# Gated cross-attention block followed by a routed, gated expert update

A Trainium2 kernel in raw Bass, and a series of changes to it. Each change is traced through the code, then its result is given.

The kernel works on 64 units of 256 columns, eight per batch, with two batches of `x` resident in `X`. Each engine walks the same `TICKS`, and the numbers in `SLOTS` and `ENDS` fix where each step of a unit stands in that engine's queue; a unit takes 16 slots. For each unit the tensor engine makes scores, ScalarE the exponentials in `P`, VectorE block transposes into `T`, and `move` carries `T` by 16 DMAs into `PT` for the product with the values. Columns of `T` and `PT` from 20 on carry updated columns of `X`, `HLAG` units later, to the router product in `PR`, and after eight units a batch is routed, scaled, mixed and stored. Semaphore counts are the only order between engines.

## The inputs

The reference program's inputs, by name, type and shape:

~~~text
x: float32 [8, 512, 2048]
ctx_4096: float32 [8, 512, 2048]
mask_Bx1x4096_ff1: float32 [8, 1, 2048]
g_xattn: float32 [1]
g_ffn: float32 [1]
L0_xattn_Wq: float32 [256, 512]
L0_xattn_bq: float32 [256]
L0_xattn_Wk: float32 [256, 512]
L0_xattn_bk: float32 [256]
L0_xattn_Wv: float32 [256, 512]
L0_xattn_bv: float32 [256]
L0_xattn_Wo: float32 [512, 256]
L0_xattn_bo: float32 [512]
L0_ffn_router_weight: float32 [64, 2048]
L0_ffn_router_bias: float32 [64]
L0_ffn_expert_bias: float32 [64, 2048]
~~~

## The kernel

This version passes the check below. Parts that the changes do not touch are left out, as marked.

~~~python
from contextlib import ExitStack
import concourse.bass as bass
from concourse import mybir
F32 = mybir.dt.float32
F32R = mybir.dt.float32r
BF16 = mybir.dt.bfloat16
F16 = mybir.dt.float16
ALU = mybir.AluOpType
ACT = mybir.ActivationFunctionType
AX = mybir.AxisListType
NB, D, S = 8, 512, 2048
DT = D // 128
E = 256
H, DH = 8, 32
W = 128
U = 256
NU = S // U
SB = S // 128
NX = 64
EPS = 1e-5
BIG = 1e9
QSCALE = 1.0 / float(DH) ** 0.5
def bf16_parts(v):
    import numpy as np
    parts, rest = [], np.float32(v)
    for _ in range(3):
        bits = np.array([rest], np.float32).view(np.uint32)
        bits = (bits + 0x7FFF + ((bits >> 16) & 1)) & np.uint32(0xFFFF0000)
        p = bits.view(np.float32)[0]
        parts.append(float(p))
        rest = np.float32(rest - p)
    return parts
SLOTS = dict(
    rows=-11.5, z32=-25.5, z_hi=-20, z_lo=-14.75, q=-14.5, q_ev=-5.25, k=-11, k_ev=-7.5,
    c_hi=-16.75, c_lo=-12.25, v=-12.25, v_ev=-5.5, v_gap=-2.75,
    S=-1.25, top=4, exp=3.5, e_gap=0.25, tp=7, td=7.75, mv=7.25, PV=20, on=23.5,
    gelu=22.25, mg=17, ot_hi=23.5, ot_lo=25, WO=29.5, WO_gap=3.25, xt=32.75, x1=34.5, bn2=44,
    hT=32.5, hT_gap=0, ht_hi=33.5, ht_lo=28.25, R=52.25,
    turn=39.25, t_hi=52, t_lo=55, t_R=55.75, t_gap=0.5, late=14.75,
    norm2=29.75, c_base=37.25, L=33.75, LT=34, c_top=39.5, c_exp=39.25, c_w=41.25, c_sc=43.75, wT=39.75, wt_hi=44, wt_lo=45, mix=43, m_gap=0.75,
    sx=47, sx_gap=1.5, x2=46, rl=50.75, rl_gap=0.75,
    x_1=13.25, x_gap=2.25, bn1=74.5, bn1_gap=1.75, norm1=102,
)
ENDS = {
    ("exp", 1): 0, ("tp", 1): 0.25, ("td", 1): 1.25, ("mv", 1): -1.75, ("PV", 1): 3.75, ("on", 1): 5.5,
    ("gelu", 1): 0.5, ("ot_hi", 1): 5.25, ("ot_lo", 1): 3.75, ("WO", 1): -3.5, ("xt", 1): 2.75, ("x1", 1): -4.25,
    ("bn2", 1): -3.75, ("hT", 1): 11.25, ("ht_hi", 1): 6.75, ("ht_lo", 1): 12.25, ("R", 1): -4.75,
    ("gelu", 2): 7.25, ("ot_hi", 2): 8.75, ("ot_lo", 2): 0, ("WO", 2): -9.5, ("xt", 2): -5.75, ("x1", 2): -0.25,
    ("hT", 2): 4.75, ("ht_hi", 2): 14.25, ("ht_lo", 2): 22.75, ("hT", 3): -2, ("ht_hi", 3): 17.75, ("ht_lo", 3): 7.75, ("bn2", 3): 3.5, ("R", 3): 16.5,
}
NRW = 3
G_IDENT, G_HALF = 2, 6
V_SUM, V_PICK, V_SEL, V_ONES3, V_BQ = 2, 3, 3 + NRW, 4 + NRW, 5 + NRW
V_KEEP, V_SW = 4, 7
TA = 1
HLAG = 2
def gated_block_kernel(nc, x, ctx, mask, g_x, g_f, wqT, wkT, wvT, woT, bq, bk, bv, bo, wrT, rb, eb, out):
    with ExitStack() as st:
        def sb(name, shape, dt=F32):
            return st.enter_context(nc.sbuf_tensor(name, shape, dt))
        def pb(name):
            return st.enter_context(nc.psum_tensor(name, [128, 512], F32))
        def sem(name):
            return st.enter_context(nc.semaphore("s_" + name))
        def f32(ap):
            return ap.bitcast(F32)
        TU = NB * NU
        TP = 2 * TU
        NC, NV, NR, NO = 2, 4, 7, 3
        C = SLOTS
        X = [sb(f"X{i}", [128, DT, S]) for i in range(2)]
        wqk_hi = sb("wqk_hi", [128, DT, 2 * E], F32R)
        wqk_lo = sb("wqk_lo", [128, DT, 2 * E], F32R)
        wv_hi = sb("wv_hi", [128, DT, E], F32R)
        wv_lo = sb("wv_lo", [128, DT, E], F32R)
        wo_hi = sb("wo_hi", [128, 2, D], F32R)
        wo_lo = sb("wo_lo", [128, 2, D], F32R)
        wr2 = sb("wr2", [128, SB, 2 * NX], F32R)
        eb2 = sb("eb2", [128, S], F32R)
        z32 = sb("z32", [128, DT, U])
        z_hi = sb("z_hi", [128, DT, U], F32R)
        z_lo = sb("z_lo", [128, DT, U], F32R)
        cx = [sb(f"cx{i}", [128, DT, W]) for i in range(NC)]
        cx_hi = sb("cx_hi", [128, DT, W], F32R)
# ... lines 85 to 87 left out
        P = sb("P", [128, 16, W])
        T = sb("T", [128, 4, 28, 32])
        PT = sb("PT", [128, 4, 28, 32])
        v32 = [sb(f"v32_{i}", [128, E]) for i in range(NV)]
        nmx = [sb(f"nmx{i}", [128, 16]) for i in range(2)]
        den = [sb(f"den{i}", [128, 16]) for i in range(2)]
        rden = sb("rden", [128, 16])
        sel = [sb(f"sel{i}", [128, 4, W], BF16) for i in range(NRW)]
        pick = sb("pick", [128, 1])
# ... lines 97 to 115 left out
        L = sb("L", [128, D])
# ... lines 117 to 123 left out
        sc = sb("sc", [128, DT, 8])
        wt_hi = sb("wt_hi", [128, DT, 128], F32R)
        wt_lo = sb("wt_lo", [128, DT, 128], F32R)
        onef = sb("onef", [128, 128])
        half = sb("half", [128, DT])
# ... lines 129 to 133 left out
        PR = pb("PR")
        BQ, BK, TG, TF, BV, BO = 0, 2, 4, 5, 6, 8
# ... lines 136 to 142 left out
        keep = stage[:, 1, 128:320].bitcast(BF16).rearrange("p (k i) -> p k i", k=3)
        mneg = stage[:, 1, 320:448]
        rows_d = nc.dram_tensor("rows_d", (3, 128, 128), BF16, kind="Internal").ap()
        xv = x.rearrange("b (t p) s -> b t p s", p=128)
        ov = out.rearrange("b (t p) s -> b t p s", p=128)
        cv = ctx.rearrange("b (t p) s -> b p t s", p=128)
        mflat = mask.rearrange("b o s -> (b o) s")
        sm_small, sm_wq, sm_wk, sm_wv, sm_mT, sm_wo = (sem("w_" + n) for n in ("x", "q", "k", "v", "mT", "o"))
        sm_rb, sm_wr, sm_eb, sm_rowsd = (sem("w_" + n) for n in ("rb", "r", "eb", "rows"))
        g_set, v_set, v_w, v_m, a_w, a_tg, pe_set = (sem(n) for n in (
            "g_set", "v_set", "v_w", "v_m", "a_w", "a_tg", "pe_set"))
        x_half = [sem(f"xh{t}") for t in range(DT)]
        x_in = [[sem(f"x{i}_{t}") for t in range(DT)] for i in range(2)]
        cx_in = [sem(f"cx{i}") for i in range(NC)]
        rows_in = [sem(f"rows{i}") for i in range(NRW)]
        mg_in = [sem(f"mg{i}") for i in range(2)]
        out_done = [sem(f"out{t}") for t in range(DT)]
        bn1_v, agg1_v, neg1_v, rstd1_g = (sem(n) for n in ("bn1", "agg1", "neg1", "rstd1"))
        st_a = sem("st")
        z32_g, zhi_a, zlo_g, qk_pe, q_a, k_v = (sem(n) for n in ("z32", "zhi", "zlo", "qk", "q", "k"))
        cxhi_a, cxlo_g, v_pe, v_a = (sem(n) for n in ("cxhi", "cxlo", "vpe", "v"))
        s_pe, nmx_v, exp_a, rden_v, tp_v, td_v, pv_pe, on_v = (sem(n) for n in ("S", "nmx", "exp", "rden", "tp", "td", "PV", "on"))
        pt_in = sem("pt")
        gelu_a, othi_a, otlo_g, wo_pe, xt_v, x1_g = (sem(n) for n in ("gelu", "othi", "otlo", "WO", "xt", "x1"))
        bn2_v, agg2_v, neg2_v, rstd2_g, ht_pe, hthi_a, htlo_v, htlo_g, r_pe = (sem(n) for n in (
            "bn2", "agg2", "neg2", "rstd2", "hT", "hthi", "htlo", "htlo_g", "R"))
        turn_v = sem("turn")
        l_a, lt_pe, dm_v, base_v, gate_v, lg_v, t8_v, neg_v, mr_v, sel_v, ex_a, w2_v, ac_v = (sem(n) for n in (
            "L", "LT", "dm", "base", "gate", "lg", "t8", "neg", "mr", "sel", "ex", "w2", "ac"))
        wm_v, wT_pe, wthi_a, wtlo_v, mix_pe, sx_a, x2_v = (sem(n) for n in (
            "wm", "wT", "wthi", "wtlo", "mix", "sx", "x2"))
        TICKS = range(-32 * 8, 8 * (128 * (NB + 1) + 96))
        TF0 = TU - HLAG
        SPLIT = -48
        LATE_V, LATE_A, NEXT_A, NEXT_V = 50, 24, -40, -49
        REST_V = 128 * (TU - 2) + 8 * 40
        def due(t, lag, slots=16, count=TU):
            n, r = divmod(t - round(8 * lag), round(8 * slots))
            return (n,) if r == 0 and 0 <= n < count else ()
        def end(name, u):
            return C[name] + ENDS.get((name, TU - u), 0)
        def units(t, name, gap=0):
            moved = [TU - back for n, back in ENDS if n == name and t == 128 * (TU - back) + round(8 * (end(n, TU - back) + gap))]
            return sorted(moved + [u for u in due(t, C[name] + gap) if (name, TU - u) not in ENDS])
        def batch(t, lag):
            return due(t, 128 + lag, 128, NB)
        def after(t, lag):
            return due(t, 128 + lag + C["late"], 128, NB - 1) + tuple(b for b in due(t, 128 + lag, 128, NB) if b == NB - 1)
        def o_parts(u):
            return (z_hi[:, 0:2, :], z_hi[:, 2:4, :]) if u == TU - 1 else (ot_hi, ot_lo)
        def x_loaded(b, t):
            return x_in[b % 2][t], 16 * (1 + 4 * (b // 2)) if b % 2 == 0 else 16 * 4 * (b // 2 + 1)
        def blocks(ap):
            return ap.rearrange("p (t a i) -> p a t i", t=DT, a=4)
        def by_block(ap):
            return ap.rearrange("p (a t i) -> p a t i", t=DT, a=4)
        def turned(w):
            return PT[:, :, 20 + 4 * w:24 + 4 * w, :]
        def out_value(b):
            return 16 * 4 * (b + 1)
# ... lines 203 to 205 left out
        def take(key, t, held, freed_by, n):
            at, i, last_reader, k = min(free)
            free.remove((at, i, last_reader, k))
            bank_of[key] = i, last_reader, k
            free.append((t + round(8 * held), i, freed_by, n))
# ... lines 211 to 237 left out
        def bank(kind, n):
            return ring[bank_of[kind, n][0]]
        @block.tensor
        def _(e):
            def keep_on(o, n):
                for _ in range(n):
                    e.matmul(o, wqk_hi[:, 0, 0:128], eb2[:, 0:512], True, True)
# ... lines 245 to 280 left out
            def scores(u):
# ... lines 282 to 293 left out
                for w in range(2):
                    cols = slice(w * W, (w + 1) * W)
                    for m in range(2):
                        for g in range(4):
                            head = slice(32 * g, 32 * g + 32)
                            o = bank("S", 4 * u + g)[:, (2 * m + w) * W:(2 * m + w + 1) * W]
                            last = e.matmul(o, q32[u % 2][head, m, cols], k32[u % 2][head, m, cols], False, w == 1 and m == 1)
                last.then_inc(s_pe, 1)
            def weigh(u):
                _, freed, n = bank_of["PV", u]
# ... lines 304 to 306 left out
                if u == TU - 1:
                    keep_on(bank("PV", u)[:], 2)
                e.wait_ge(pt_in, 256 * (u + 1))
                for w in range(2):
                    p = 2 * u + w
                    for m in range(2):
                        for g in range(4):
                            h = 4 * m + g
                            o = bank("PV", u)[32 * g:32 * g + 32, m * U + w * W:m * U + (w + 1) * W]
                            last = e.matmul(o, v32[p % NV][:, h * DH:(h + 1) * DH], PT[:, :, 4 * g + 2 * m + w, :], True, True)
                last.then_inc(pv_pe, 1)
            def project_out(u, j):
                _, freed, n = bank_of["WO", 2 * u + j]
# ... lines 320 to 354 left out
            def r_mm(u, a):
# ... lines 356 to 366 left out
                e.matmul(PR[:], wr2[:, 2 * c + a, :], ht_hi[a][:], c == 0 and a == 0, False)
                e.matmul(PR[:], wr2[:, 2 * c + a, :], ht_lo[a][:], False, c == NU - 1 and a == 1).then_inc(r_pe, 1)
            def c_turn(b):
                _, freed, k = bank_of["LT", b]
                if freed:
                    e.wait_ge(freed, k)
                if b == NB - 1:
                    keep_on(bank("LT", b)[:], 3)
                e.wait_ge(l_a, b + 1)
                for t in range(DT):
                    last = e.matmul(bank("LT", b)[:, t * NX:(t + 1) * NX], L[:, t * 128:(t + 1) * 128], id2[:], True, True)
                last.then_inc(lt_pe, 1)
            def w_turn(b):
                _, freed, k = bank_of["wT", b]
                if freed:
                    e.wait_ge(freed, k)
                if b == NB - 1:
                    keep_on(bank("wT", b)[:], 20)
                e.wait_ge(w2_v, b + 1)
                for t in range(DT):
                    last = e.transpose(bank("wT", b)[:, t * 128:(t + 1) * 128], w2[:, t, :, :].rearrange("p a x -> p (a x)"), ident[:])
                last.then_inc(wT_pe, 1)
            def mix(b, t, c):
                i = (b * DT + t) * 4 + c
                _, freed, k = bank_of["mix", i]
# ... lines 392 to 400 left out
                e.matmul(bank("mix", i)[:], wt_hi[:, t, :], eb2[:, cols], True, False)
                e.matmul(bank("mix", i)[:], wt_lo[:, t, :], eb2[:, cols], False, True).then_inc(mix_pe, 1)
            for t in TICKS:
                if t == SPLIT:
# ... lines 405 to 421 left out
                for a in range(2):
                    for u in units(t, "hT", C["hT_gap"] * a):
                        if u >= TF0:
                            r_turn(u, a)
                    for u in due(t, C["t_R"] + C["t_gap"] * a, count=TF0):
                        r_mm(u, a)
                    for u in units(t, "R", C["hT_gap"] * a):
                        if u >= TF0:
                            r_mm(u, a)
                for b in after(t, C["LT"]):
                    c_turn(b)
                for b in after(t, C["wT"]):
                    w_turn(b)
                for i in range(16):
                    for b in after(t, C["mix"] + C["m_gap"] * i):
                        mix(b, i // 4, i % 4)
        @block.sync
        def _(e):
            def load_ctx(p):
                b, w = divmod(p, S // W)
                if p >= NC:
                    e.wait_ge(cxlo_g, p - NC + 1)
                e.dma_start(cx[p % NC][:], cv[b][:, :, w * W:(w + 1) * W]).then_inc(cx_in[p % NC], 16)
            def load_weight(u):
                b, c = divmod(u, NU)
                if u >= 2:
                    e.wait_ge(xt_v, 2 * (u - 1))
                e.dma_start(mg[u % 2][:], mflat[b:b + 1, c * U:(c + 1) * U].to_broadcast([128, U])).then_inc(mg_in[u % 2], 16)
            def load_rows(u):
                if u >= NRW:
                    e.wait_ge(s_pe, u - NRW + 1)
                elif u == 0:
                    e.wait_ge(sm_rowsd, 16)
                    e.wait_ge(v_set, V_SEL)
                for g in range(4):
                    e.dma_start(sel[u % NRW][32 * g + 12:32 * g + 15, :, :].rearrange("k (m w) i -> k m (w i)", m=2),
                                rows_d[:, 2 * u:2 * u + 2, :].rearrange("k w i -> k (w i)").unsqueeze(1).to_broadcast(
                                    [3, 2, U])).then_inc(rows_in[u % NRW], 16)
            def move(u):
                e.wait_ge(tp_v, 4 * (u + 1))
                e.wait_ge(td_v, u + 1)
                if u:
                    e.wait_ge(on_v, u)
                if u > HLAG:
                    e.wait_ge(htlo_g, 2 * (u - HLAG))
                n = 28 if u >= HLAG else 20
                if u >= HLAG:
                    e.wait_ge(turn_v, u - HLAG + 1)
                for b in range(4):
                    for a in range(4):
                        e.dma_start(PT[32 * b:32 * b + 32, a, 0:n, :], T[32 * a:32 * a + 32, b, 0:n, :]).then_inc(pt_in, 16)
            def load_x(b, t, c):
                if b >= 2:
                    e.wait_ge(out_done[t], out_value(b - 2))
                e.dma_start(X[b % 2][:, t, c * 512:(c + 1) * 512],
                            xv[b, t, :, c * 512:(c + 1) * 512]).then_inc(x_in[b % 2][t], 16)
            def store(b, t, c):
                e.wait_ge(x2_v, (b * DT + t) * 4 + c + 1)
                e.dma_start(ov[b, t, :, c * 512:(c + 1) * 512], X[b % 2][:, t, c * 512:(c + 1) * 512]).then_inc(out_done[t], 16)
            for t in range(DT):
                e.dma_start(X[0][:, t, 0:1024], xv[0, t, :, 0:1024]).then_inc(x_half[t], 16)
                e.dma_start(X[0][:, t, 1024:S], xv[0, t, :, 1024:S]).then_inc(x_in[0][t], 16)
# ... lines 484 to 494 left out
            e.dma_start(wost, woT.rearrange("(k p) n -> p k n", p=128)).then_inc(sm_wo, 16)
            e.dma_start(rbb[:], rb[None, :].to_broadcast([128, NX])).then_inc(sm_rb, 16)
            e.dma_start(wrst, wrT.rearrange("(k p) n -> p k n", p=128)).then_inc(sm_wr, 16)
            e.dma_start(ebst[0:NX, :], eb).then_inc(sm_eb, 16)
            e.dma_start(ebst[NX:128, :], eb).then_inc(sm_eb, 16)
            for t in TICKS:
                for u in due(t, C["rows"]):
                    load_rows(u)
                for u in due(t, C["mg"]):
# ... lines 504 to 510 left out
                for i in range(16):
                    for b in after(t, C["x2"] + C["m_gap"] * i):
                        store(b, i // 4, i % 4)
                    for b in after(t, C["rl"] + C["rl_gap"] * i):
                        if b + 2 < NB:
                            load_x(b + 2, i // 4, i % 4)
                for i in due(t, C["x_1"], C["x_gap"], 16):
                    if i == 0:
                        e.wait_ge(v_w, 8)
# ... lines 520 to 525 left out
        def _(e):
            def z_high(u):
                e.wait_ge(qk_pe, 2 * u)
                e.wait_ge(z32_g, u + 2)
                e.activation(z_hi[:], z32[:], ACT.Copy).then_inc(zhi_a, 1)
            def q_full(u):
                if u >= 2:
                    e.wait_ge(s_pe, u - 1)
                if u == 0:
                    e.wait_ge(v_set, V_BQ)
                e.wait_ge(qk_pe, 2 * u + 1)
                e.activation(q32[u % 2][:, 0, :], bank("q", u)[:, 0:U], ACT.Identity, bias=cst[:, BQ:BQ + 1])
                e.activation(q32[u % 2][:, 1, :], bank("q", u)[:, U:2 * U], ACT.Identity,
                             bias=cst[:, BQ + 1:BQ + 2]).then_inc(q_a, 1)
            def c_high(p):
                if p:
                    e.wait_ge(v_pe, p)
                e.wait_ge(cx_in[p % NC], 16 * (p // NC + 1))
                e.activation(cx_hi[:], cx[p % NC][:], ACT.Copy).then_inc(cxhi_a, 1)
            def v_full(p):
                if p >= NV and p % 2 == 0:
                    e.wait_ge(pv_pe, (p - NV) // 2 + 1)
                e.wait_ge(v_pe, p + 1)
                e.activation(v32[p % NV][:], bank("v", p)[:, 0:E], ACT.Copy).then_inc(v_a, 1)
            def expo(u, g):
                if u:
                    e.wait_ge(tp_v, 4 * (u - 1) + g + 1)
                e.wait_ge(nmx_v, 4 * u + g + 1)
                for k in range(4):
                    n = 4 * g + k
                    last = e.activation(P[:, n, :], bank("S", 4 * u + g)[:, k * W:(k + 1) * W], ACT.Exp,
                                        bias=nmx[u % 2][:, n:n + 1], accum_out=den[u % 2][:, n:n + 1])
                last.then_inc(exp_a, 1)
            def gelu(u):
                e.wait_ge(on_v, u + 1)
                for m in range(2):
                    last = e.activation(o32[u % NO][:, m, :], o32[u % NO][:, m, :], ACT.Gelu, bias=cst[:, BV + m:BV + m + 1])
                last.then_inc(gelu_a, 1)
            def o_high(u):
                if u == TU - 1:
                    e.wait_ge(qk_pe, 2 * TU)
                elif u:
                    e.wait_ge(wo_pe, 2 * u)
                e.wait_ge(gelu_a, u + 1)
                e.activation(o_parts(u)[0][:], o32[u % NO][:], ACT.Copy).then_inc(othi_a, 1)
            def r_high(u, a):
                n = 2 * u + a
                if u:
                    e.wait_ge(r_pe, n - 1)
                if u < TF0:
                    e.wait_ge(pt_in, 256 * (u + HLAG + 1))
                    e.activation(by_block(ht_hi[a][:]), turned(a), ACT.Copy).then_inc(hthi_a, 1)
                else:
                    e.wait_ge(ht_pe, n - 2 * TF0 + 1)
                    e.activation(by_block(ht_hi[a][:]), blocks(bank("hT", n)[:]), ACT.Copy).then_inc(hthi_a, 1)
            def c_logits(b):
                if b:
                    e.wait_ge(lt_pe, b)
                e.wait_ge(r_pe, 2 * NU * (b + 1))
                e.activation(blocks(L[:]), by_block(PR[:]), ACT.Copy).then_inc(l_a, 1)
            def c_exp(b):
                e.wait_ge(neg_v, b + 1)
                for t in range(DT):
                    last = e.activation(ex[:, t, :], lg[:, t, :], ACT.Exp, bias=sc[:, t, 0:1], accum_out=sc[:, t, 1:2])
                last.then_inc(ex_a, 1)
            def w_high(b):
                if b:
                    e.wait_ge(mix_pe, 16 * b)
                e.wait_ge(wT_pe, b + 1)
                e.activation(wt_hi[:], bank("wT", b)[:].rearrange("p (q t) -> p q t", q=DT), ACT.Copy).then_inc(wthi_a, 1)
            def scale_x(b, t):
                if t == 0:
                    e.wait_ge(ac_v, b + 1)
                pieces = (slice(0, 512), slice(512, S)) if b == NB - 1 and t == 0 else (slice(0, S),)
                for cols in pieces:
                    xs = X[b % 2][:, t, cols]
                    e.activation(xs, xs, ACT.Identity, bias=sc[:, t, 7:8], scale=sc[:, t, 6:7]).then_inc(sx_a, 1)
# ... lines 603 to 606 left out
            e.wait_ge(x_half[TA], 16)
            e.dma_start(cst[:, TG:TG + 1], g_x[None, :].to_broadcast([128, 1])).then_inc(sm_small, 16)
            e.dma_start(cst[:, TF:TF + 1], g_f[None, :].to_broadcast([128, 1])).then_inc(sm_small, 16)
            e.dma_start(cst[:, BQ:BQ + 2], bq).then_inc(sm_small, 16)
            e.dma_start(cst[:, BK:BK + 2], bk).then_inc(sm_small, 16)
# ... lines 612 to 617 left out
            e.activation(nm0[:], acc[:, 0:1], ACT.Copy, scale=-1.0 / S).then_inc(st_a, 1)
            e.activation(mv[:, TA, 0:1], acc[:, 0:1], ACT.Copy, scale=1.0 / S).then_inc(st_a, 1)
            e.wait_ge(st_a, 3)
            e.activation(z32[:].rearrange("p t i -> p (t i)").bitcast(BF16), X[0][:, TA, :], ACT.Square, bias=nm0[:],
                         accum_out=acc[:, 1:2]).then_inc(st_a, 1)
            e.wait_ge(st_a, 5)
            e.activation(mv[:, TA, 1:2], acc[:, 1:2], ACT.Copy, scale=1.0 / S).then_inc(st_a, 1)
            e.wait_ge(sm_wq, 16)
            e.activation(wqk_hi[:, :, 0:E], wst[:, :, 0:E], ACT.Copy, scale=QSCALE).then_inc(a_w, 1)
            for i, h in enumerate((slice(0, 2), slice(2, 4))):
                e.wait_ge(z32_g, 1 + i)
                e.activation(z_hi[:, h, :], z32[:, h, :], ACT.Copy).then_inc(zhi_a, 1)
            e.wait_ge(sm_wk, 16)
            e.activation(wqk_hi[:, :, E:2 * E], wst[:, :, E:2 * E], ACT.Copy).then_inc(a_w, 1)
# ... lines 632 to 635 left out
            for t in TICKS:
# ... lines 637 to 657 left out
                for g in range(4):
                    for u in units(t, "exp", C["e_gap"] * g):
                        expo(u, g)
                for u in units(t, "gelu"):
                    gelu(u)
                for u in units(t, "ot_hi"):
                    o_high(u)
                for a in range(2):
                    for u in due(t, C["t_hi"] + C["t_gap"] * a, count=TF0):
                        r_high(u, a)
                    for u in units(t, "ht_hi", C["hT_gap"] * a):
                        if u >= TF0:
                            r_high(u, a)
                for b in after(t, C["L"]):
                    c_logits(b)
                for b in after(t, C["c_exp"]):
                    c_exp(b)
                for b in after(t, C["wt_hi"]):
                    w_high(b)
                for i in range(DT):
                    for b in after(t, C["sx"] + C["sx_gap"] * i):
                        scale_x(b, i)
        @block.vector
        def _(e):
            def k_full(u):
                if u >= 2:
                    e.wait_ge(s_pe, u - 1)
                e.wait_ge(qk_pe, 2 * u + 2)
                e.tensor_tensor(k32[u % 2][:], bank("k", u)[:].rearrange("p (m i) -> p m i", m=2),
                                cst[:, BK:BK + 2].unsqueeze(2).to_broadcast([128, 2, U]), ALU.add).then_inc(k_v, 1)
            def top(u):
                if u >= 2:
                    e.wait_ge(exp_a, 4 * (u - 1))
                e.wait_ge(s_pe, u + 1)
                for g in range(4):
                    e.tensor_reduce(nmx[u % 2][:, 4 * g:4 * g + 4], bank("S", 4 * u + g)[:].rearrange("p (k j) -> p k j", k=4),
                                    AX.X, ALU.max, negate=True).then_inc(nmx_v, 1)
            def turn_p(u, g):
                if u:
                    e.wait_ge(pt_in, 256 * u)
                e.wait_ge(exp_a, 4 * u + g + 1)
                e.transpose(T[:, :, 4 * g:4 * g + 4, :].rearrange("p b k i -> p k b i"),
                            P[:, 4 * g:4 * g + 4, :].rearrange("p k (b j) -> p k b j", b=4)).then_inc(tp_v, 1)
            def turn_d(u):
                e.wait_ge(exp_a, 4 * (u + 1))
                e.reciprocal(rden[:], den[u % 2][:]).then_inc(rden_v, 1)
                e.wait_ge(rden_v, u + 1)
                if u:
                    e.wait_ge(pt_in, 256 * u)
                e.transpose(T[:, :, 16:20, :], rden[:].rearrange("p (b k) -> p b k", b=4).unsqueeze(3).to_broadcast([128, 4, 4, 32])).then_inc(td_v, 1)
            def divide(u):
                if u >= NO:
                    e.wait_ge(otlo_g, u - NO + 1)
                e.wait_ge(pv_pe, u + 1)
                e.tensor_tensor(o32[u % NO][:].rearrange("p m (w a i) -> p (m w) a i", w=2, a=4),
                                bank("PV", u)[:].rearrange("p (k a i) -> p k a i", k=4, a=4),
                                PT[:, :, 16:20, :].rearrange("p a k i -> p k a i"), ALU.mult).then_inc(on_v, 1)
            def weigh_out(u, j):
                n = 2 * u + j
                if n >= 2:
                    e.wait_ge(x1_g, n - 1)
                if j == 0:
                    e.wait_ge(mg_in[u % 2], 16 * (u // 2 + 1))
                e.wait_ge(wo_pe, n + 1)
                for q_ in range(2):
                    t = 2 * j + q_
                    last = e.scalar_tensor_tensor(out=xt[j][:, q_, :], in0=bank("WO", n)[:, q_ * U:(q_ + 1) * U],
                                                  scalar=cst[:, BO + t:BO + t + 1], in1=mg[u % 2][:], op0=ALU.add, op1=ALU.mult)
                last.then_inc(xt_v, 1)
            def stats2(b, r, tiles=range(DT)):
                if b and r == 0:
                    e.wait_ge(agg2_v, DT * b)
                last_unit = b * NU + 2 * r + 1
                if last_unit < TU - 1:
                    e.wait_ge(x1_g, 2 * (last_unit + 1))
                for t in tiles:
                    if last_unit == TU - 1 and t % 2 == 0:
                        e.wait_ge(x1_g, 2 * last_unit + 1 + t // 2)
                    e.bn_stats(bn2[:, t, r, :], X[b % 2][:, t, r * 512:(r + 1) * 512]).then_inc(bn2_v, 1)
            def norm2(b):
                e.wait_ge(bn2_v, 16 * (b + 1))
                for t in range(DT):
                    e.bn_aggr(mv2[:, t, :], bn2[:, t, :, :].rearrange("p a c -> p (a c)")).then_inc(agg2_v, 1)
                if b:
                    e.wait_ge(ac_v, b)
                e.wait_ge(agg2_v, DT * (b + 1))
                e.tensor_scalar(ln2[:, 0, :], mv2[:, :, 0], -1.0, None, ALU.mult).then_inc(neg2_v, 1)
                e.tensor_scalar(ln2[:, 1, :], mv2[:, :, 1], EPS, None, ALU.add).then_inc(neg2_v, 1)
            def turn_h(u):
                e.wait_ge(pt_in, 256 * (u + HLAG))
                b, c = divmod(u, NU)
                e.wait_ge(x1_g, 2 * (u + 1))
                e.transpose(T[:, :, 20:28, :].rearrange("p q (w t) i -> p w q t i", w=2),
                            X[b % 2][:, :, c * U:(c + 1) * U].rearrange("p t (w q i) -> p w q t i", w=2, q=4)).then_inc(turn_v, 1)
            def r_low(u, a):
                n = 2 * u + a
                e.wait_ge(r_pe, n - 1)
                e.wait_ge(hthi_a, n + 1)
                e.tensor_tensor(by_block(ht_lo[a][:]), blocks(bank("hT", n)[:]), by_block(f32(ht_hi[a][:])),
                                ALU.subtract).then_inc(htlo_v, 1)
            def c_base(b):
                if b == 0:
                    e.wait_ge(sm_rb, 16)
# ... lines 761 to 770 left out
                last.then_inc(base_v, 1)
            def c_top(b):
                e.wait_ge(base_v, b + 1)
                e.wait_ge(lt_pe, b + 1)
# ... lines 775 to 791 left out
            def c_weights(b):
                e.wait_ge(ex_a, b + 1)
                e.reciprocal(sc[:, :, 3:4], sc[:, :, 1:2]).then_inc(wm_v, 1)
                e.wait_ge(sel_v, b + 1)
                e.tensor_tensor(ex[:], ex[:], lr[:], ALU.mult).then_inc(wm_v, 1)
                if b:
                    e.wait_ge(wT_pe, b)
                e.wait_ge(wm_v, 4 * b + 2)
                e.tensor_tensor(w2[:], ex[:].unsqueeze(2).to_broadcast([128, DT, 2, NX]),
                                sc[:, :, 3:4].unsqueeze(3).to_broadcast([128, DT, 2, NX]), ALU.mult).then_inc(w2_v, 1)
            def c_scale(b):
                e.wait_ge(w2_v, b + 1)
                e.tensor_reduce(sc[:, :, 5:6], w2[:, :, 0, :], AX.X, ALU.add).then_inc(wm_v, 1)
                e.wait_ge(gate_v, b + 1)
                e.wait_ge(wm_v, 4 * b + 3)
                e.tensor_tensor(sc[:, :, 4:5], sc[:, :, 5:6], gate[:, 0, :].unsqueeze(2), ALU.mult).then_inc(wm_v, 1)
                e.tensor_tensor(sc[:, :, 7:8], sc[:, :, 5:6], gate[:, 1, :].unsqueeze(2), ALU.mult)
                e.wait_ge(wm_v, 4 * b + 4)
                e.tensor_scalar(sc[:, :, 6:7], sc[:, :, 4:5], 1.0, None, ALU.add).then_inc(ac_v, 1)
            def w_low(b):
                if b:
                    e.wait_ge(mix_pe, 16 * b)
                e.wait_ge(wthi_a, b + 1)
                e.tensor_tensor(wt_lo[:], bank("wT", b)[:].rearrange("p (q t) -> p q t", q=DT), f32(wt_hi[:]),
                                ALU.subtract).then_inc(wtlo_v, 1)
            def add_mix(b, t, c):
                i = (b * DT + t) * 4 + c
                xs = X[b % 2][:, t, c * 512:(c + 1) * 512]
                if c == 0:
                    e.wait_ge(sx_a, b * DT + t + 1 + (b == NB - 1 and t > 0))
                elif b == NB - 1 and t == 0 and c == 1:
                    e.wait_ge(sx_a, b * DT + 2)
                e.wait_ge(mix_pe, i + 1)
                e.tensor_tensor(xs, xs, bank("mix", i)[:], ALU.add).then_inc(x2_v, 1)
            def input_stats(b, t, r):
                if b == 0 and r == 0:
                    e.wait_ge(x_half[t], 16)
                if r == (0 if b else 2):
                    if b and t == 0:
                        e.wait_ge(agg1_v, DT * b - 1)
                    xl, k = x_loaded(b, t)
                    e.wait_ge(xl, k)
                e.bn_stats(bnst[:, t, r, :], X[b % 2][:, t, r * 512:(r + 1) * 512]).then_inc(bn1_v, 1)
            def input_norm(b):
# ... lines 836 to 841 left out
                for t in range(DT):
                    if b or t != TA:
                        e.bn_aggr(mv[:, t, :], bnst[:, t, :, :].rearrange("p a c -> p (a c)")).then_inc(agg1_v, 1)
                if b == 0:
                    e.wait_ge(st_a, 6)
                e.wait_ge(agg1_v, DT * (b + 1) - 1)
                e.tensor_scalar(ln[:, 0, :], mv[:, :, 0], -1.0, None, ALU.mult).then_inc(neg1_v, 1)
                e.tensor_scalar(ln[:, 1, :], mv[:, :, 1], EPS, None, ALU.add).then_inc(neg1_v, 1)
            e.memset(oneb[:], 1.0).then_inc(v_set, 1)
            e.memset(onef[:], 1.0).then_inc(v_set, 1)
# ... lines 852 to 857 left out
            def q_low(m):
                cols = slice(m * 128, (m + 1) * 128)
                e.scalar_tensor_tensor(out=wqk_lo[:, :, cols], in0=wst[:, :, cols], scalar=QSCALE,
                                       in1=f32(wqk_hi[:, :, cols]), op0=ALU.mult, op1=ALU.subtract).then_inc(v_w, 1)
# ... lines 862 to 881 left out
            for i, h in enumerate((slice(0, 2), slice(2, 4))):
                e.wait_ge(zhi_a, 1 + i)
                e.tensor_tensor(z_lo[:, h, :], z32[:, h, :], f32(z_hi[:, h, :]), ALU.subtract).then_inc(zlo_g, 1)
            q_low(1)
            e.wait_ge(sm_small, 96)
# ... lines 887 to 893 left out
            for t in TICKS:
# ... lines 895 to 903 left out
                if t == NEXT_V:
                    e.wait_ge(qk_pe, 2)
                    e.wait_ge(zhi_a, 3)
                    e.tensor_tensor(z_lo[:], z32[:], f32(z_hi[:]), ALU.subtract).then_inc(zlo_g, 1)
                if t == LATE_V:
                    e.wait_ge(a_w, 5)
# ... lines 910 to 962 left out
        def _(e):
            def z_full(u):
                b, c = divmod(u, NU)
                ln = ln1[b % 2]
                e.wait_ge(rstd1_g, b + 1)
                e.wait_ge(zlo_g, u + 1)
                for t in range(DT):
                    last = e.tensor_scalar(z32[:, t, :], X[b % 2][:, t, c * U:(c + 1) * U], ln[:, 0, t:t + 1],
                                           ln[:, 2, t:t + 1], ALU.add, ALU.mult)
                last.then_inc(z32_g, 1)
            def z_low(u):
                e.wait_ge(qk_pe, 2 * u)
                e.wait_ge(zhi_a, u + 2)
                e.tensor_tensor(z_lo[:], z32[:], f32(z_hi[:]), ALU.subtract).then_inc(zlo_g, 1)
            def c_low(p):
                if p:
                    e.wait_ge(v_pe, p)
                e.wait_ge(cxhi_a, p + 1)
                e.tensor_tensor(cx_lo[:], cx[p % NC][:], f32(cx_hi[:]), ALU.subtract).then_inc(cxlo_g, 1)
            def add_x(u, j):
                b, c = divmod(u, NU)
                xs = X[b % 2][:, 2 * j:2 * j + 2, c * U:(c + 1) * U]
                e.wait_ge(xt_v, 2 * u + j + 1)
                e.tensor_tensor(xs, xs, xt[j][:], ALU.add).then_inc(x1_g, 1)
            def o_low(u):
                e.wait_ge(othi_a, u + 1)
                o_hi, o_lo = o_parts(u)
                e.tensor_tensor(o_lo[:], o32[u % NO][:], f32(o_hi[:]), ALU.subtract).then_inc(otlo_g, 1)
            def r_low(u, a):
                n = 2 * u + a
                if u:
                    e.wait_ge(r_pe, n - 1)
                e.wait_ge(hthi_a, n + 1)
                e.tensor_tensor(by_block(ht_lo[a][:]), turned(a), by_block(f32(ht_hi[a][:])), ALU.subtract).then_inc(htlo_g, 1)
            def norm2(b):
                e.wait_ge(neg2_v, 2 * (b + 1))
                e.tensor_tensor(ln2[:, 2, :], ln2[:, 1, :], half[:], ALU.pow).then_inc(rstd2_g, 1)
            def input_norm(b):
                ln = ln1[b % 2]
                e.wait_ge(neg1_v, 2 * (b + 1))
                e.tensor_tensor(ln[:, 2, :], ln[:, 1, :], half[:], ALU.pow).then_inc(rstd1_g, 1)
# ... lines 1004 to 1039 left out
def kernel(x, ctx_4096, mask_Bx1x4096_ff1, g_xattn, g_ffn, L0_xattn_Wq, L0_xattn_bq, L0_xattn_Wk, L0_xattn_bk,
# ... lines 1041 to 1045 left out
    def c(a):
        return np.ascontiguousarray(np.asarray(a))
# ... lines 1048 to 1056 left out
    args = [nc.dram_tensor("in_" + n, a.shape, mybir.dt.from_np(a.dtype), kind="ExternalInput").ap()
            for n, a in arrays.items()]
    args.append(nc.dram_tensor("out_y", (NB, D, S), F32, kind="ExternalOutput").ap())
# ... lines 1060 to 1063 left out
~~~

## The check

Each version is built for the chip and then run in the instruction-level simulator with its race detector on. The run must end, and the outputs must be finite and agree with the reference within bounds. A version can fail by a data race (a PSUM bank conflict among them), a semaphore race, a deadlock, NaN or inf, wrong values, a read of memory that it has not written, or a refusal by the build. The simulator fills memory that was never written with NaN and refuses most reads of bytes that still belong to an earlier tile.

## Change 1, to the kernel above

This one passes the check and is taken as given; a later change starts from it.

~~~diff
--- before.py
+++ after.py
@@ -161,7 +161,7 @@
         st_a = sem("st")
         z32_g, zhi_a, zlo_g, qk_pe, q_a, k_v = (sem(n) for n in ("z32", "zhi", "zlo", "qk", "q", "k"))
         cxhi_a, cxlo_g, v_pe, v_a = (sem(n) for n in ("cxhi", "cxlo", "vpe", "v"))
-        s_pe, nmx_v, exp_a, rden_v, tp_v, td_v, pv_pe, on_v = (sem(n) for n in ("S", "nmx", "exp", "rden", "tp", "td", "PV", "on"))
+        s_pe, nmx_v, exp_a, rden_v, tp_v, pv_pe, on_v = (sem(n) for n in ("S", "nmx", "exp", "rden", "tp", "PV", "on"))
         pt_in = sem("pt")
         gelu_a, othi_a, otlo_g, wo_pe, xt_v, x1_g = (sem(n) for n in ("gelu", "othi", "otlo", "WO", "xt", "x1"))
         bn2_v, agg2_v, neg2_v, rstd2_g, ht_pe, hthi_a, htlo_v, htlo_g, r_pe = (sem(n) for n in (
@@ -458,8 +458,7 @@
                                 rows_d[:, 2 * u:2 * u + 2, :].rearrange("k w i -> k (w i)").unsqueeze(1).to_broadcast(
                                     [3, 2, U])).then_inc(rows_in[u % NRW], 16)
             def move(u):
-                e.wait_ge(tp_v, 4 * (u + 1))
-                e.wait_ge(td_v, u + 1)
+                e.wait_ge(tp_v, 5 * (u + 1))
                 if u:
                     e.wait_ge(on_v, u)
                 if u > HLAG:
@@ -548,9 +547,10 @@
                 e.wait_ge(v_pe, p + 1)
                 e.activation(v32[p % NV][:], bank("v", p)[:, 0:E], ACT.Copy).then_inc(v_a, 1)
             def expo(u, g):
-                if u:
-                    e.wait_ge(tp_v, 4 * (u - 1) + g + 1)
-                e.wait_ge(nmx_v, 4 * u + g + 1)
+                if g == 0:
+                    if u:
+                        e.wait_ge(tp_v, 5 * u)
+                    e.wait_ge(nmx_v, 4 * (u + 1))
                 for k in range(4):
                     n = 4 * g + k
                     last = e.activation(P[:, n, :], bank("S", 4 * u + g)[:, k * W:(k + 1) * W], ACT.Exp,
@@ -573,7 +573,8 @@
                 if u:
                     e.wait_ge(r_pe, n - 1)
                 if u < TF0:
-                    e.wait_ge(pt_in, 256 * (u + HLAG + 1))
+                    if a == 0:
+                        e.wait_ge(pt_in, 256 * (u + HLAG + 1))
                     e.activation(by_block(ht_hi[a][:]), turned(a), ACT.Copy).then_inc(hthi_a, 1)
                 else:
                     e.wait_ge(ht_pe, n - 2 * TF0 + 1)
@@ -693,7 +694,7 @@
                     e.tensor_reduce(nmx[u % 2][:, 4 * g:4 * g + 4], bank("S", 4 * u + g)[:].rearrange("p (k j) -> p k j", k=4),
                                     AX.X, ALU.max, negate=True).then_inc(nmx_v, 1)
             def turn_p(u, g):
-                if u:
+                if u and g == 0:
                     e.wait_ge(pt_in, 256 * u)
                 e.wait_ge(exp_a, 4 * u + g + 1)
                 e.transpose(T[:, :, 4 * g:4 * g + 4, :].rearrange("p b k i -> p k b i"),
@@ -702,9 +703,7 @@
                 e.wait_ge(exp_a, 4 * (u + 1))
                 e.reciprocal(rden[:], den[u % 2][:]).then_inc(rden_v, 1)
                 e.wait_ge(rden_v, u + 1)
-                if u:
-                    e.wait_ge(pt_in, 256 * u)
-                e.transpose(T[:, :, 16:20, :], rden[:].rearrange("p (b k) -> p b k", b=4).unsqueeze(3).to_broadcast([128, 4, 4, 32])).then_inc(td_v, 1)
+                e.transpose(T[:, :, 16:20, :], rden[:].rearrange("p (b k) -> p b k", b=4).unsqueeze(3).to_broadcast([128, 4, 4, 32])).then_inc(tp_v, 1)
             def divide(u):
                 if u >= NO:
                     e.wait_ge(otlo_g, u - NO + 1)
~~~

## Change 2, on top of change 1

This one passes the check and is taken as given; later changes start from it.

~~~diff
--- before.py
+++ after.py
@@ -31,22 +31,22 @@
         rest = np.float32(rest - p)
     return parts
 SLOTS = dict(
-    rows=-11.5, z32=-25.5, z_hi=-20, z_lo=-14.75, q=-14.5, q_ev=-5.25, k=-11, k_ev=-7.5,
-    c_hi=-16.75, c_lo=-12.25, v=-12.25, v_ev=-5.5, v_gap=-2.75,
-    S=-1.25, top=4, exp=3.5, e_gap=0.25, tp=7, td=7.75, mv=7.25, PV=20, on=23.5,
-    gelu=22.25, mg=17, ot_hi=23.5, ot_lo=25, WO=29.5, WO_gap=3.25, xt=32.75, x1=34.5, bn2=44,
-    hT=32.5, hT_gap=0, ht_hi=33.5, ht_lo=28.25, R=52.25,
-    turn=39.25, t_hi=52, t_lo=55, t_R=55.75, t_gap=0.5, late=14.75,
-    norm2=29.75, c_base=37.25, L=33.75, LT=34, c_top=39.5, c_exp=39.25, c_w=41.25, c_sc=43.75, wT=39.75, wt_hi=44, wt_lo=45, mix=43, m_gap=0.75,
-    sx=47, sx_gap=1.5, x2=46, rl=50.75, rl_gap=0.75,
-    x_1=13.25, x_gap=2.25, bn1=74.5, bn1_gap=1.75, norm1=102,
+    rows=-11.75, z32=-25.75, z_hi=-17.25, z_lo=-17.5, q=-11, q_ev=-12, k=-9, k_ev=-6.5,
+    c_hi=-13.25, c_lo=-10.5, v=-10, v_ev=-6.75, v_gap=-5,
+    S=0.5, top=2.75, exp=5.75, e_gap=1.25, tp=7.5, td=12.75, mv=13, PV=20.75, on=21.75,
+    gelu=24, mg=5, ot_hi=25.25, ot_lo=29.25, WO=30, WO_gap=1.5, xt=32, x1=35.25, bn2=39.5,
+    hT=39.75, hT_gap=0.25, ht_hi=42.25, ht_lo=44.5, R=49.75,
+    turn=41, t_hi=56, t_lo=57.5, t_R=60, t_gap=0.25, late=16,
+    norm2=25.25, c_base=28.75, L=33.25, LT=36.75, c_top=35.5, c_exp=37.25, c_w=41.25, c_sc=42.75, wT=40.5, wt_hi=41.25, wt_lo=42.5, mix=44.5, m_gap=0.25,
+    sx=44.75, sx_gap=1.5, x2=46.5, rl=51.75, rl_gap=1,
+    x_1=10.0, x_gap=3.75, bn1=74, bn1_gap=1.25, norm1=96.75,
 )
 ENDS = {
-    ("exp", 1): 0, ("tp", 1): 0.25, ("td", 1): 1.25, ("mv", 1): -1.75, ("PV", 1): 3.75, ("on", 1): 5.5,
-    ("gelu", 1): 0.5, ("ot_hi", 1): 5.25, ("ot_lo", 1): 3.75, ("WO", 1): -3.5, ("xt", 1): 2.75, ("x1", 1): -4.25,
-    ("bn2", 1): -3.75, ("hT", 1): 11.25, ("ht_hi", 1): 6.75, ("ht_lo", 1): 12.25, ("R", 1): -4.75,
-    ("gelu", 2): 7.25, ("ot_hi", 2): 8.75, ("ot_lo", 2): 0, ("WO", 2): -9.5, ("xt", 2): -5.75, ("x1", 2): -0.25,
-    ("hT", 2): 4.75, ("ht_hi", 2): 14.25, ("ht_lo", 2): 22.75, ("hT", 3): -2, ("ht_hi", 3): 17.75, ("ht_lo", 3): 7.75, ("bn2", 3): 3.5, ("R", 3): 16.5,
+    ("exp", 1): 0, ("tp", 1): 0, ("td", 1): 0, ("mv", 1): 0, ("PV", 1): -3, ("on", 1): -3,
+    ("gelu", 1): -3, ("ot_hi", 1): -3, ("ot_lo", 1): -5, ("WO", 1): -4, ("xt", 1): -4, ("x1", 1): -4,
+    ("bn2", 1): -6, ("hT", 1): -6, ("ht_hi", 1): -6, ("ht_lo", 1): -6, ("R", 1): -6,
+    ("gelu", 2): 0, ("ot_hi", 2): 0, ("ot_lo", 2): 0, ("WO", 2): 0, ("xt", 2): 0, ("x1", 2): 0,
+    ("hT", 2): 0, ("ht_hi", 2): 0, ("ht_lo", 2): 0, ("hT", 3): 0, ("ht_hi", 3): 0, ("ht_lo", 3): 0, ("bn2", 3): 0, ("R", 3): 0,
 }
 NRW = 3
 G_IDENT, G_HALF = 2, 6
@@ -547,10 +547,9 @@
                 e.wait_ge(v_pe, p + 1)
                 e.activation(v32[p % NV][:], bank("v", p)[:, 0:E], ACT.Copy).then_inc(v_a, 1)
             def expo(u, g):
-                if g == 0:
-                    if u:
-                        e.wait_ge(tp_v, 5 * u)
-                    e.wait_ge(nmx_v, 4 * (u + 1))
+                if u:
+                    e.wait_ge(tp_v, 4 * (u - 1) + g + 1)
+                e.wait_ge(nmx_v, 4 * u + g + 1)
                 for k in range(4):
                     n = 4 * g + k
                     last = e.activation(P[:, n, :], bank("S", 4 * u + g)[:, k * W:(k + 1) * W], ACT.Exp,
~~~

## Change 3, on top of change 2

~~~diff
--- before.py
+++ after.py
@@ -161,7 +161,7 @@
         st_a = sem("st")
         z32_g, zhi_a, zlo_g, qk_pe, q_a, k_v = (sem(n) for n in ("z32", "zhi", "zlo", "qk", "q", "k"))
         cxhi_a, cxlo_g, v_pe, v_a = (sem(n) for n in ("cxhi", "cxlo", "vpe", "v"))
-        s_pe, nmx_v, exp_a, rden_v, tp_v, pv_pe, on_v = (sem(n) for n in ("S", "nmx", "exp", "rden", "tp", "PV", "on"))
+        s_pe, nmx_v, exp_a, rden_v, tp_v, td_v, pv_pe, on_v = (sem(n) for n in ("S", "nmx", "exp", "rden", "tp", "td", "PV", "on"))
         pt_in = sem("pt")
         gelu_a, othi_a, otlo_g, wo_pe, xt_v, x1_g = (sem(n) for n in ("gelu", "othi", "otlo", "WO", "xt", "x1"))
         bn2_v, agg2_v, neg2_v, rstd2_g, ht_pe, hthi_a, htlo_v, htlo_g, r_pe = (sem(n) for n in (
@@ -458,7 +458,8 @@
                                 rows_d[:, 2 * u:2 * u + 2, :].rearrange("k w i -> k (w i)").unsqueeze(1).to_broadcast(
                                     [3, 2, U])).then_inc(rows_in[u % NRW], 16)
             def move(u):
-                e.wait_ge(tp_v, 5 * (u + 1))
+                e.wait_ge(tp_v, 4 * (u + 1))
+                e.wait_ge(td_v, u + 1)
                 if u:
                     e.wait_ge(on_v, u)
                 if u > HLAG:
@@ -572,8 +573,7 @@
                 if u:
                     e.wait_ge(r_pe, n - 1)
                 if u < TF0:
-                    if a == 0:
-                        e.wait_ge(pt_in, 256 * (u + HLAG + 1))
+                    e.wait_ge(pt_in, 256 * (u + HLAG + 1))
                     e.activation(by_block(ht_hi[a][:]), turned(a), ACT.Copy).then_inc(hthi_a, 1)
                 else:
                     e.wait_ge(ht_pe, n - 2 * TF0 + 1)
@@ -693,7 +693,7 @@
                     e.tensor_reduce(nmx[u % 2][:, 4 * g:4 * g + 4], bank("S", 4 * u + g)[:].rearrange("p (k j) -> p k j", k=4),
                                     AX.X, ALU.max, negate=True).then_inc(nmx_v, 1)
             def turn_p(u, g):
-                if u and g == 0:
+                if u:
                     e.wait_ge(pt_in, 256 * u)
                 e.wait_ge(exp_a, 4 * u + g + 1)
                 e.transpose(T[:, :, 4 * g:4 * g + 4, :].rearrange("p b k i -> p k b i"),
@@ -702,7 +702,9 @@
                 e.wait_ge(exp_a, 4 * (u + 1))
                 e.reciprocal(rden[:], den[u % 2][:]).then_inc(rden_v, 1)
                 e.wait_ge(rden_v, u + 1)
-                e.transpose(T[:, :, 16:20, :], rden[:].rearrange("p (b k) -> p b k", b=4).unsqueeze(3).to_broadcast([128, 4, 4, 32])).then_inc(tp_v, 1)
+                if u:
+                    e.wait_ge(pt_in, 256 * u)
+                e.transpose(T[:, :, 16:20, :], rden[:].rearrange("p (b k) -> p b k", b=4).unsqueeze(3).to_broadcast([128, 4, 4, 32])).then_inc(td_v, 1)
             def divide(u):
                 if u >= NO:
                     e.wait_ge(otlo_g, u - NO + 1)
~~~

The change gives `turn_d` its own semaphore `td_v` and puts back the repeated `pt_in` waits in `turn_p`, `turn_d` and `r_high`. Two things are to be checked: whether the `tp_v` threshold in `expo(u, g)` matches the number of increments `tp_v` now gets per unit, and whether `move(u)` starts only after all four `turn_p` transposes and `turn_d(u)` have written `T`.

`turn_d` now raises `td_v`, so `tp_v` gets four increments per unit, one from each `turn_p`. Units 0 to u - 2 give `4 * (u - 1)`, and `turn_p(u - 1, 0)` to `turn_p(u - 1, g)` give g + 1 more. The sum is exactly the threshold in `expo(u, g)`, so the reader of `P[:, 4 * g:4 * g + 4, :]` is done before the same four rows are written again. `turn_p(u - 1, g)` itself needs no exponentials later than those of unit u - 1, which stand 16 slots earlier in the scalar queue.

`move(u)` asks for `tp_v` at `4 * (u + 1)` and `td_v` at `u + 1`. `turn_p(u + 1, g)` and `turn_d(u + 1)` both wait for `pt_in` at `256 * (u + 1)`, which only the DMAs of `move(u)` complete, so neither count can hold an increment of the next unit. All five writes of `T` are therefore finished. `td=12.75` stands before `mv=13`. The repeated waits ask for values that `turn_p(u, 0)` and `r_high(u, 0)` have already seen on the same queues, and `pt_in` never falls.

Verdict: it passes the check.

Result: the version passed the check.

## Change 4, on top of change 2

~~~diff
--- before.py
+++ after.py
@@ -547,9 +547,10 @@
                 e.wait_ge(v_pe, p + 1)
                 e.activation(v32[p % NV][:], bank("v", p)[:, 0:E], ACT.Copy).then_inc(v_a, 1)
             def expo(u, g):
-                if u:
-                    e.wait_ge(tp_v, 4 * (u - 1) + g + 1)
-                e.wait_ge(nmx_v, 4 * u + g + 1)
+                if g == 0:
+                    if u:
+                        e.wait_ge(tp_v, 5 * u)
+                    e.wait_ge(nmx_v, 4 * (u + 1))
                 for k in range(4):
                     n = 4 * g + k
                     last = e.activation(P[:, n, :], bank("S", 4 * u + g)[:, k * W:(k + 1) * W], ACT.Exp,
@@ -693,7 +694,7 @@
                     e.tensor_reduce(nmx[u % 2][:, 4 * g:4 * g + 4], bank("S", 4 * u + g)[:].rearrange("p (k j) -> p k j", k=4),
                                     AX.X, ALU.max, negate=True).then_inc(nmx_v, 1)
             def turn_p(u, g):
-                if u and g == 0:
+                if u:
                     e.wait_ge(pt_in, 256 * u)
                 e.wait_ge(exp_a, 4 * u + g + 1)
                 e.transpose(T[:, :, 4 * g:4 * g + 4, :].rearrange("p b k i -> p k b i"),
~~~

The change makes `expo` wait on `tp_v` and `nmx_v` only at `g == 0`, for whole units, and makes every `turn_p` wait on `pt_in`. Two things are to be checked: whether everything that brings `tp_v` to `5 * u` and `nmx_v` to `4 * (u + 1)` can run before `expo(u, 0)`, and whether `turn_d(u)` is ordered after the DMAs of `move(u - 1)`.

`turn_d` still counts on `tp_v`, so units 0 to u - 1 bring it to `5 * u`. The last of these increments, from `turn_d(u - 1)` at vector slot 16u - 3.25, needs `exp_a` at `4 * u`, and those exponentials stand ahead of `expo(u, 0)` at 16u + 5.75. `turn_p(u, 0)` needs `exp_a` at `4 * u + 1`, so unit u adds nothing early. `nmx_v` reaches `4 * (u + 1)` in `top(u)` at 16u + 2.75, whose four reductions follow one wait on `s_pe` and, from u = 2, one on `exp_a` at `4 * (u - 1)`, met by unit u - 2. `expo(u, 1)` to `expo(u, 3)` follow in the in-order scalar queue and find both counts met.

`turn_d(u)` has no `pt_in` wait of its own. `turn_p(u, 0)` at `tp=7.5` waits for `256 * u`, reached when the 16 DMAs of `move(u - 1)` have added 16 each, and `td=12.75` stands behind it in the in-order vector queue. So `T[:, :, 16:20, :]` is written only after it was read. The other three `turn_p` calls ask for the same, already reached value.

Verdict: it passes the check.

Result: the version passed the check.

## Change 5, on top of change 2

~~~diff
--- before.py
+++ after.py
@@ -161,7 +161,7 @@
         st_a = sem("st")
         z32_g, zhi_a, zlo_g, qk_pe, q_a, k_v = (sem(n) for n in ("z32", "zhi", "zlo", "qk", "q", "k"))
         cxhi_a, cxlo_g, v_pe, v_a = (sem(n) for n in ("cxhi", "cxlo", "vpe", "v"))
-        s_pe, nmx_v, exp_a, rden_v, tp_v, pv_pe, on_v = (sem(n) for n in ("S", "nmx", "exp", "rden", "tp", "PV", "on"))
+        s_pe, nmx_v, exp_a, rden_v, tp_v, td_v, pv_pe, on_v = (sem(n) for n in ("S", "nmx", "exp", "rden", "tp", "td", "PV", "on"))
         pt_in = sem("pt")
         gelu_a, othi_a, otlo_g, wo_pe, xt_v, x1_g = (sem(n) for n in ("gelu", "othi", "otlo", "WO", "xt", "x1"))
         bn2_v, agg2_v, neg2_v, rstd2_g, ht_pe, hthi_a, htlo_v, htlo_g, r_pe = (sem(n) for n in (
@@ -458,7 +458,8 @@
                                 rows_d[:, 2 * u:2 * u + 2, :].rearrange("k w i -> k (w i)").unsqueeze(1).to_broadcast(
                                     [3, 2, U])).then_inc(rows_in[u % NRW], 16)
             def move(u):
-                e.wait_ge(tp_v, 5 * (u + 1))
+                e.wait_ge(tp_v, 4 * (u + 1))
+                e.wait_ge(td_v, u + 1)
                 if u:
                     e.wait_ge(on_v, u)
                 if u > HLAG:
@@ -572,8 +573,7 @@
                 if u:
                     e.wait_ge(r_pe, n - 1)
                 if u < TF0:
-                    if a == 0:
-                        e.wait_ge(pt_in, 256 * (u + HLAG + 1))
+                    e.wait_ge(pt_in, 256 * (u + HLAG + 1))
                     e.activation(by_block(ht_hi[a][:]), turned(a), ACT.Copy).then_inc(hthi_a, 1)
                 else:
                     e.wait_ge(ht_pe, n - 2 * TF0 + 1)
@@ -702,7 +702,9 @@
                 e.wait_ge(exp_a, 4 * (u + 1))
                 e.reciprocal(rden[:], den[u % 2][:]).then_inc(rden_v, 1)
                 e.wait_ge(rden_v, u + 1)
-                e.transpose(T[:, :, 16:20, :], rden[:].rearrange("p (b k) -> p b k", b=4).unsqueeze(3).to_broadcast([128, 4, 4, 32])).then_inc(tp_v, 1)
+                if u:
+                    e.wait_ge(pt_in, 256 * u)
+                e.transpose(T[:, :, 16:20, :], rden[:].rearrange("p (b k) -> p b k", b=4).unsqueeze(3).to_broadcast([128, 4, 4, 32])).then_inc(td_v, 1)
             def divide(u):
                 if u >= NO:
                     e.wait_ge(otlo_g, u - NO + 1)
~~~

The change moves the `turn_d` increment to its own semaphore `td_v`, with a `pt_in` wait there, and makes every `r_high` wait on `pt_in`. Two things are to be checked: whether `turn_p(u, g)` for `g` above 0 writes `T` only after the DMAs of `move(u - 1)` have read it, and whether the `tp_v` thresholds in `move` and `expo` match its increments per unit.

`turn_p(u, 0)` waits for `pt_in` at `256 * u`, which is reached when all 16 DMAs of `move(u - 1)` have added their 16. `turn_p(u, 1)` to `turn_p(u, 3)` have no such wait, but they come after `turn_p(u, 0)` in the vector queue. That queue runs in order, so the unmet wait holds them, and they write their parts of `T` after the reads. `turn_d(u)` carries the wait itself.

`tp_v` is raised only by `turn_p` now, four times per unit, and `td_v` once. `move(u)` asks for `4 * (u + 1)` and `u + 1`. `turn_p(u + 1, 0)` is held until `move(u)` has landed, so these counts contain units 0 to u and nothing later. `expo(u, g)` asks for `4 * (u - 1) + g + 1`: four for each of u - 1 units and g + 1 of unit u - 1, so `turn_p(u - 1, g)` has read its rows of `P`. Its exponentials stand 16 slots ahead. The added wait in `r_high(u, 1)` repeats the value that `r_high(u, 0)` has just passed, so it delays nothing.

Verdict: it passes the check.

Result: the version passed the check.

## Change 6, on top of change 2

~~~diff
--- before.py
+++ after.py
@@ -36,7 +36,7 @@
     S=0.5, top=2.75, exp=5.75, e_gap=1.25, tp=7.5, td=12.75, mv=13, PV=20.75, on=21.75,
     gelu=24, mg=5, ot_hi=25.25, ot_lo=29.25, WO=30, WO_gap=1.5, xt=32, x1=35.25, bn2=39.5,
     hT=39.75, hT_gap=0.25, ht_hi=42.25, ht_lo=44.5, R=49.75,
-    turn=41, t_hi=56, t_lo=57.5, t_R=60, t_gap=0.25, late=16,
+    turn=58, t_hi=66, t_lo=68, t_R=72, t_gap=0.25, late=16,
     norm2=25.25, c_base=28.75, L=33.25, LT=36.75, c_top=35.5, c_exp=37.25, c_w=41.25, c_sc=42.75, wT=40.5, wt_hi=41.25, wt_lo=42.5, mix=44.5, m_gap=0.25,
     sx=44.75, sx_gap=1.5, x2=46.5, rl=51.75, rl_gap=1,
     x_1=10.0, x_gap=3.75, bn1=74, bn1_gap=1.25, norm1=96.75,
@@ -53,7 +53,7 @@
 V_SUM, V_PICK, V_SEL, V_ONES3, V_BQ = 2, 3, 3 + NRW, 4 + NRW, 5 + NRW
 V_KEEP, V_SW = 4, 7
 TA = 1
-HLAG = 2
+HLAG = 3
 def gated_block_kernel(nc, x, ctx, mask, g_x, g_f, wqT, wkT, wvT, woT, bq, bk, bv, bo, wrT, rb, eb, out):
     with ExitStack() as st:
         def sb(name, shape, dt=F32):
@@ -547,9 +547,10 @@
                 e.wait_ge(v_pe, p + 1)
                 e.activation(v32[p % NV][:], bank("v", p)[:, 0:E], ACT.Copy).then_inc(v_a, 1)
             def expo(u, g):
-                if u:
-                    e.wait_ge(tp_v, 4 * (u - 1) + g + 1)
-                e.wait_ge(nmx_v, 4 * u + g + 1)
+                if g == 0:
+                    if u:
+                        e.wait_ge(tp_v, 5 * u)
+                    e.wait_ge(nmx_v, 4 * (u + 1))
                 for k in range(4):
                     n = 4 * g + k
                     last = e.activation(P[:, n, :], bank("S", 4 * u + g)[:, k * W:(k + 1) * W], ACT.Exp,
~~~

The change raises `HLAG` to 3, sets `turn`, `t_hi`, `t_lo` and `t_R` later, and makes `expo` wait only at `g == 0`. Two things are to be checked: whether `turn_h(u)` runs after the `move` it awaits and before the one that awaits it, and whether the `r_pe` count that `c_logits(b)` awaits needs only `r_high` calls ahead of it in the scalar queue.

`turn_h(u)` stands at slot 16u + 58 and waits for `256 * (u + 3)`, the DMAs up to `move(u + 2)` at 16u + 45. `move(u + 3)` at 16u + 61 waits for `turn_v` at u + 1, which `turn_h(u)` gives three slots before. That part is in order, and `r_high(u, 0)` at 16u + 66 follows `move(u + 3)`.

`c_logits(b)` is called through `after(t, C["L"])`, so `c_logits(0)` stands at 128 + 33.25 + 16 = 177.25 in the scalar queue. It waits for `r_pe` at `2 * NU * (b + 1)`, 16. `r_mm` adds one per call, two per unit, so units 0 to 6 give 14, and the last two must come from `r_mm(7, 0)` and `r_mm(7, 1)`. Those multiply `ht_hi[a]` and `ht_lo[a]` of unit 7, which begin with `r_high(7, a)`. With `t_hi=66` these stand at 112 + 66 = 178 and 178.25, behind `c_logits(0)`.

ScalarE takes its queue in order. `c_logits(0)` waits for 16, `r_pe` stops at 14, and the calls that would raise it are held by `c_logits(0)`. `L` is never written, so `c_turn(0)` and `c_top(0)` stop as well.

Verdict: it deadlocks.

Result: the version deadlocked.

~~~text
DeadlockException: Deadlock detected!
simulate(): machine quiescent with 35 timeline(s) still parked — deadlock:
  core 0 I-11325: parked on SemWait { wait: SyncWait { sync_type: semaphore, id: 152, ant_name: Some("s_cxlo"), wait_mode: sem_ge_imm, wait_value: Some(25), wait_reg: None }, receive_overhead_ns: 0 }
  core 0 I-13940: parked on SemWait { wait: SyncWait { sync_type: semaphore, id: 177, ant_name: Some("s_R"), wait_mode: sem_ge_imm, wait_value: Some(16), wait_reg: None }, receive_overhead_ns: 8 }
  core 0 I-13942: parked on DeviceAcquire { device: Engine { engine: Activation, component: WAIT_STAGE }, role: OTHER, parts: DeviceParts { mask: 65535, mode: 0 } }
[cut]
~~~
